# A change to a kernel

A Trainium2 kernel in raw Bass. Each change is traced through the code before it is run; then its result is given, and at the end why.

## The inputs

From the reference program:

~~~python
kernel_name = 'mk_decoder_postln_d1_seqx_r8_6c7853'
~~~

The reference program's inputs, by name, type and shape:

~~~text
x: float32 [32, 64, 256]
ctx_512: float32 [32, 64, 64]
L0_attn_Wq: float32 [256, 256]
L0_attn_bq: float32 [256]
L0_attn_Wk: float32 [256, 256]
L0_attn_bk: float32 [256]
L0_attn_Wv: float32 [256, 256]
L0_attn_bv: float32 [256]
L0_attn_Wo: float32 [256, 256]
L0_attn_bo: float32 [256]
L0_attn_alibi_slopes: float32 [16]
L0_ffn_gate_w: float32 [64, 256]
L0_ffn_w_gate_up: float32 [64, 352, 256]
L0_ffn_w_down: float32 [64, 256, 176]
L0_ffn_ws_gate_up: float32 [704, 256]
L0_ffn_ws_down: float32 [256, 352]
~~~

## The kernel

This version passes the check below. Parts that the changes do not touch are left out, as marked.

~~~python
from contextlib import ExitStack
import concourse.bass as bass
from concourse import mybir
ALU = mybir.AluOpType
ACT = mybir.ActivationFunctionType
AX = mybir.AxisListType.X
F32 = mybir.dt.float32
I32 = mybir.dt.int32
U32 = mybir.dt.uint32
P = 128
D = 256
KC = D // P
B, S = 32, 64
T = B * S
NT = T // P
H, HD = 16, 16
XH, XD, KV = 32, 8, 8
XG = XH // KV
HC = XH // KC
NE, F, TOPK = 64, 176, 6
FH = F // 2
SF = 352
SFC = ((0, 128), (128, 128), (256, 96))
LN_EPS, TOP_EPS = 1e-5, 1e-20
CAP = 30.0
ROW = 272
C_TOK, C_W, C_E = D, D + 1, D + 1 + TOPK
REGION = T + P
PAD_ROW = NE * REGION
NB = 160
WS = 4
WGU, WDN = KC * 2 * F, 2 * D
W_SLOT = WGU + WDN
XS = 4
GROUP = 4
N512 = 512
def wait(eng, sem, value):
    if isinstance(value, int) and value <= 0:
        return
    eng.wait_ge(sem, value)
class Steps:
    def __init__(self, eng, sem, run, total, spare=None):
        self.eng, self.sem, self.base, self.total, self.n = eng, sem, run * total, total, 0
        self.spare = spare
    def then(self, instruction, alone=False):
        self.n += 1
        assert self.n <= self.total
        instruction.then_inc(self.sem, 1)
        self.eng.wait_ge(self.sem, self.base + self.n)
        if alone:
            self.eng.sem_inc(self.spare, 1)
NEWTON = 3
GUESS = 0x5F3759DF
NEWTON_STEPS = 2 + 2 * NEWTON
def newton_steps(g, steps, mv, rstd, tmp, alone):
    v = tmp[:, 0:1]
    steps.then(g.tensor_scalar(v, mv[:, 1:2], LN_EPS, -8192.0 ** 2, ALU.add, ALU.mult), alone)
    steps.then(g.tensor_scalar(rstd.bitcast(I32), v.bitcast(I32), -0.5, float(GUESS - (1 << 30)), ALU.mult, ALU.add), alone)
    for grown in (1, 2, 16):
        steps.then(g.tensor_scalar(tmp[:, 1:2], rstd, rstd, v, ALU.mult, ALU.mult), alone)
        steps.then(g.tensor_scalar(rstd, tmp[:, 1:2], 3.0 * grown ** 2, rstd, ALU.add, ALU.mult), alone)
def decoder(nc, x, xT, ctxT, ctx, wqT, wkT, wvT, woT, bq, bk, bv, bo, slopes, gwT, wgu, wdn, wsgu, wsda, wsdb, out):
    with ExitStack() as stack:
        def sb(name, shape, dt=F32):
            return stack.enter_context(nc.sbuf_tensor(name, shape, dt))
        def sem(name):
            return stack.enter_context(nc.semaphore(name))
        rows_d = nc.dram_tensor("rows_d", [PAD_ROW + P, ROW], F32, kind="Internal").ap()
        acc_d = [nc.dram_tensor(f"acc{q}_d", [T + P, D], F32, kind="Internal").ap() for q in range(XS)]
        tab_d = nc.dram_tensor("tab_d", [8, P], F32, kind="Internal").ap()
        tabi_d = nc.dram_tensor("tabi_d", [8, P], I32, kind="Internal").ap()
        ps = stack.enter_context(nc.psum_tensor("ps", [P, 8, N512], F32))
        x_sb = sb("x_sb", [P, NT, ROW])
        xT_sb = sb("xT_sb", [P, KC, T])
        share = xT_sb[:, :, :].rearrange("p c t -> p (c t)").rearrange("p (i d) -> p i d", i=NT)
        reg_qk = sb("reg_qk", [P, 2 * KC * T])
        qT = reg_qk[:, 0:KC * T].rearrange("p (c t) -> p c t", c=KC)
        kT = reg_qk[:, KC * T:].rearrange("p (c t) -> p c t", c=KC)
        xkey = reg_qk[:, :].rearrange("p (r c h t) -> p r c h t", r=2, c=KC, h=HC)
        NV = NT * H * 2 * (HD + 1)
        reg_v = sb("reg_v", [P, NV])
        v_sb = reg_v[:, :].rearrange("p (i h b e) -> p i h b e", i=NT, h=H, b=2)
        XP = HC * S
        xprob = reg_v[:, 0:4 * XP].rearrange("p (r c n) -> p r c n", r=2, c=KC)
        x2T = reg_v[:, 4 * XP:4 * XP + KC * T].rearrange("p (c t) -> p c t", c=KC)
        NQ = 2 * KC * 8 * P
# ... lines 87 to 90 left out
        def carve(n):
            at[0] += n
            return reg_q[:, at[0] - n:at[0]]
# ... lines 94 to 102 left out
        bias = sb("bias", [P, H, S])
        cbuf = sb("cbuf", [P, 4 * D])
        ctxn, ctxnT = (cbuf[:, q * 2 * D:(q + 1) * 2 * D].rearrange("p (r n) -> p r n", r=2) for q in range(2))
        NXV = 2 * KV * 2 * (XD + 1)
        xvr = cbuf[:, 0:2 * NXV].rearrange("p (r b k n) -> p r b k n", r=2, b=2, k=KV)
        x1r = sb("x1r", [P, 2, D])
        x1T = sb("x1T", [P, 2, KC, P])
        xpT = prob
        xval = sb("xval", [P, B, KV, 2, XD + 1])
        NVR = 2 * H * (HD + 1)
        vbuf = sb("vbuf", [P, 2 * NVR])
        vr = vbuf[:, :].rearrange("p (r h n) -> p r h n", r=2, h=H)
        x2r = vbuf[:, 0:2 * D].rearrange("p (r n) -> p r n", r=2)
        x2Tr = vbuf[:, 2 * D:4 * D].rearrange("p (r c t) -> p r c t", r=2, c=KC)
        res = sb("res", [P, 2, D])
# ... lines 118 to 121 left out
        gw_sb = sb("gw_sb", [P, KC, NE])
# ... lines 123 to 126 left out
        ident, ones, tri = sb("ident", [P, P]), sb("ones", [P, P]), sb("tri", [P, P])
# ... lines 128 to 134 left out
        lstats, lmv, lrs = sb("lstats", [P, 6]), sb("lmv", [P, 2]), sb("lrs", [P, 1])
        ltmp, ltmpi, nblki, wsi = sb("ltmp", [P, 2]), sb("ltmpi", [P, 1], I32), sb("nblki", [P, NE], I32), sb("wsi", [P, 2], I32)
        logit, lmax, lnmax = sb("logit", [P, NE]), sb("lmax", [P, 1]), sb("lnmax", [P, 1])
        pexp, psum, prs, pr = sb("pexp", [P, NE]), sb("psum", [P, 1]), sb("prs", [P, 1]), sb("pr", [P, NE])
        top, topi, topf = sb("top", [P, 8]), sb("topi", [P, 8], U32), sb("topf", [P, 8])
        tsum, trec = sb("tsum", [P, 1]), sb("trec", [P, 1])
        hot = reg_q[:, 0:2 * TOPK * NE].rearrange("p (r k e) -> p r k e", r=2, k=TOPK)
        hpos = reg_q[:, 2 * TOPK * NE:3 * TOPK * NE].rearrange("p (k e) -> p k e", k=TOPK)
        xtmp = reg_q[:, 3 * TOPK * NE:3 * TOPK * NE + D]
        sel, pos, slotf = sb("sel", [P, 2, NE]), sb("pos", [P, NE]), sb("slotf", [P, TOPK])
        slot = sb("slot", [P, NT * 8], I32)
        off = sb("off", [P, NE])
# ... lines 147 to 169 left out
        sc_mm, biased, tanhed, exped, masked = sem("sc_mm"), sem("biased"), sem("tanhed"), sem("exped"), sem("masked")
        pv_mm, ctx_rec, ctx_n, ctx_t, ctx_ev, o_mm, o_res, x1_done = (
            sem(n) for n in ("pv_mm", "ctx_rec", "ctx_n", "ctx_t", "ctx_ev", "o_mm", "o_res", "x1_done"))
        ln_part, ln_stat, ln_steps, ln_rs = (sem(n) for n in ("ln_part", "ln_stat", "ln_steps", "ln_rs"))
        kr_in = [sem("kr_in0"), sem("kr_in1")]
        xz, xk_in, xvr_in = sem("xz"), [sem("xk_in0"), sem("xk_in1")], [sem("xvr_in0"), sem("xvr_in1")]
        x1r_in, x1_t, x1_ev = sem("x1r_in"), sem("x1_t"), sem("x1_ev")
        xs_mm, xs_max, xs_sub, xs_exp, xp_t, xp_ev = (
            sem(n) for n in ("xs_mm", "xs_max", "xs_sub", "xs_exp", "xp_t", "xp_ev"))
        xv_mm, xn_steps, xc_free, x2_done, x2r_in, x2_t, x2_ev, x2T_in = (
            sem(n) for n in ("xv_mm", "xn_steps", "xc_free", "x2_done", "x2r_in", "x2_t", "x2_ev", "x2T_in"))
        lg_mm, lg_in, lg_steps, lg_max, lg_exp, ra_steps, sel_in = (
            sem(n) for n in ("lg_mm", "lg_in", "lg_steps", "lg_max", "lg_exp", "ra_steps", "sel_in"))
        rk_mm, rb_steps, rk_free, slot_in, scat = sem("rk_mm"), sem("rb_steps"), sem("rk_free"), sem("slot_in"), sem("scat")
        tb_cols, tb_t, tb_row, tb_d, tb_in, tb_off, pads, pool_pads = (
            sem(n) for n in ("tb_cols", "tb_t", "tb_row", "tb_d", "tb_in", "tb_off", "pads", "pool_pads"))
        sg_mm, sg_act, sh_in, sd_mm, sd_ev = sem("sg_mm"), sem("sg_act"), sem("sh_in"), sem("sd_mm"), sem("sd_ev")
        w_in, w_ready = [sem(f"w_in{q}") for q in range(WS)], sem("w_ready")
        xg_in = [sem(f"xg_in{q}") for q in range(XS)]
        b_t1, b_xgT, b_gu, b_silu, b_act, b_t2, b_actT, b_dn, b_y, b_meta, b_w = (
# ... lines 190 to 194 left out
        N_PADS = XS * (T + P) // P + 1 + NE // 2
        RA_N, RB_N, XN_N = 8, 3, 3
        block = stack.enter_context(nc.Block())
        def tiles(eng, step, ahead, behind):
            lo = 4
            hi = NT - 2 * ((ahead + 1) // 2)
            for i in range(-ahead, lo):
                step(i, i % 2)
            with eng.Fori(lo // 2, hi // 2) as g:
                for r in range(2):
                    step(g * 2 + r, r)
            for i in range(hi, NT + behind):
                step(i, i % 2)
        def there(i, shift=0):
            return not isinstance(i, int) or 0 <= i + shift < NT
        def half(i, r):
            return (i - r) // 2 if isinstance(i, int) else None
        @block.sync
        def _(sp):
# ... lines 214 to 218 left out
            sp.dma_start(wv_sb[:], wvT).then_inc(l_wv, 16)
            sp.dma_start(bv_sb[:], bv.to_broadcast([P, D])).then_inc(l_wv, 16)
            sp.dma_start(sl_sb[:], slopes.to_broadcast([P, H])).then_inc(l_x, 16)
            sp.dma_start(x_sb[:, :, 0:D], x).then_inc(l_x, 16)
            sp.dma_start(bo_sb[:], bo.to_broadcast([P, D])).then_inc(l_x, 16)
            sp.dma_start(wo_sb[:], woT).then_inc(l_wo, 16)
            for q in range(2):
                sp.dma_start(ctx_st[q * S:(q + 1) * S, :], ctx).then_inc(l_ctx, 16)
            sp.dma_start(gw_sb[:], gwT).then_inc(l_late, 16)
            sp.dma_start(wsgu_sb[:], wsgu).then_inc(l_late, 16)
            sp.dma_start(wsd_sb[:, 0:2, :], wsda).then_inc(l_late, 16)
# ... lines 230 to 238 left out
            def q_tile(i, r, n):
                wait(sp, sc_mm, i - 1)
                for h in range(8):
                    p = slice(HD * h, HD * (h + 1))
                    sp.dma_start(qdiag[p, r, :, h, :], qT[p, :, bass.ds(i * P, P)]).then_inc(qd_in[r], 16)
# ... lines 244 to 251 left out
            def key_tile(i, r):
                if not (isinstance(i, int) and i < 2):
                    sp.wait_ge(xs_mm, (i - 1) * KC)
                for h in range(HC):
                    sp.dma_start(xkey[XD * h:XD * (h + 1), r, :, h, :],
                                 key_rows[h // XG, :, :, bass.ds(i * P, P)]).then_inc(xk_in[r], 16)
# ... lines 258 to 262 left out
            def weights(e, q):
                w = wring[:, q * W_SLOT:(q + 1) * W_SLOT]
                sp.dma_start(w[:, 0:WGU], wgu[bass.ds(e, 1), :, :].rearrange("e p n -> (e p) n")).then_inc(w_in[q], 16)
                sp.dma_start(w[0:FH, WGU:], wdn[bass.ds(e, 1), :, :].rearrange("e p n -> (e p) n")).then_inc(w_in[q], 16)
# ... lines 267 to 295 left out
            def acc_tile(i, q):
                wait(sp, f_sum, i - XS + 1)
                for a in range(XS):
                    sp.dma_start(accl[:, q, a, :], acc_d[a][bass.ds(i * P, P), :]).then_inc(ac_in[q], 16)
# ... lines 300 to 305 left out
        def _(pool):
# ... lines 307 to 329 left out
            for q in range(2):
                p = slice(q * S, (q + 1) * S)
                g.memset(xval[p, :, :, q, XD:XD + 1], 1.0).then_inc(c_pool, 1)
                g.tensor_copy(xval[p, :, :, q, 0:XD],
                              ctx_st[p, :].rearrange("p (b k d) -> p b k d", b=B, k=KV)).then_inc(xinit, 1)
# ... lines 335 to 338 left out
            def key_tile(i, r):
                if not (isinstance(i, int) and i < 2):
                    pool.wait_ge(sc_mm, i - 1)
                    pool.sem_inc(pool_waited, 1)
                pool.dma_start(kTr[:, r, :, :], kT[:, :, bass.ds(i * P, P)]).then_inc(kr_in[r], 16)
            def value_tile(i, r):
                if not (isinstance(i, int) and i < 2):
                    pool.wait_ge(pv_mm, i - 1)
                    pool.sem_inc(pool_waited, 1)
                pool.dma_start(vr[:, r, :, :], v_sb[:, bass.ds(i, 1), :, :, :].rearrange("p i h b e -> p (i h) (b e)")).then_inc(vr_in[r], 16)
            def norm(n):
                pool.wait_ge(ln_stat, n + 1)
                alone = not isinstance(n, int)
                if alone:
                    pool.sem_inc(pool_waited, 1)
                newton_steps(g, Steps(pool, ln_steps, n, NEWTON_STEPS, pool_waited), lmv[:], lrs[:], ltmp[:], alone)
                pool.sem_inc(ln_rs, 1)
            def self_step(i, r):
                if there(i, 2):
                    key_tile(i + 2, r)
                if there(i, -1):
                    norm(i - 1)
                if there(i, 2):
                    value_tile(i + 2, r)
            tiles(pool, self_step, 2, 1)
            def cross_values(i):
                if i >= 2:
                    pool.wait_ge(xv_mm, (i - 1) * KC)
                pool.dma_start(xvr[:, i % 2, :, :, :].rearrange("p b k n -> p b (k n)"),
                               xval[:, 2 * i:2 * i + 2, :, :, :].rearrange("p b k q e -> p b (k q e)")).then_inc(xvr_in[i % 2], 16)
            def step(i):
                if there(i, 1):
                    cross_values(i + 1)
                if there(i, 2):
                    j = i + 2
                    pool.wait_ge(x1_done, j + 1)
                    wait(pool, x1_t, j - 1)
                    g.tensor_copy(x1r[:, j % 2, :], x_sb[:, j, 0:D]).then_inc(x1r_in, 1)
                if there(i):
                    norm(NT + i)
                    pool.wait_ge(x2_done, i + 1)
                    wait(pool, x2_t, i - 1)
                    g.tensor_copy(x2r[:, i % 2, :], x_sb[:, i, 0:D]).then_inc(x2r_in, 1)
                if there(i, -1):
                    j = i - 1
                    pool.wait_ge(x2_ev, j + 1)
                    g.tensor_copy(x2T[:, :, j * P:(j + 1) * P], x2Tr[:, j % 2, :, :]).then_inc(x2T_in, 1)
                if there(i, -2):
                    j = i - 2
                    pool.wait_ge(slot_in, j + 1)
                    for k in range(TOPK):
                        g.indirect_dma_start(
                            out=rows_d[:, :],
                            out_offset=bass.IndirectOffsetOnAxis(ap=slot[:, 8 * j + k:8 * j + k + 1], axis=0),
                            in_=x_sb[:, j, :], in_offset=None).then_inc(scat, 16)
            pool.wait_ge(o_mm, NT)
            for i in range(-2, NT + 2):
                step(i)
            pool.wait_ge(tb_off, 1)
            with pool.Fori(NE // 2, NE) as e:
                at_row = pool.value_load(offi[0:1, bass.ds(e, 1)], min_val=0, max_val=PAD_ROW)
                pool.dma_start(rows_d[bass.ds(at_row, P), :], pad[:]).then_inc(pool_pads, 16)
            pool.wait_ge(pads, 16 * N_PADS)
            def add_block(n, q):
                pool.wait_ge(b_y, n * XS + q + 1)
                wait(pool, added[q], n * 16)
                pool.sem_inc(pool_waited, 1)
                g.indirect_dma_start(
                    out=acc_d[q][:, :], out_offset=bass.IndirectOffsetOnAxis(ap=toks[:, q:q + 1], axis=0),
                    in_=y_sb[:, q, :], in_offset=None, compute_op=ALU.add).then_inc(added[q], 16)
# ... lines 409 to 414 left out
        def _(sc):
            a = nc.scalar
            sc.wait_ge(l_wqk, 64)
            for n in range(T // N512):
                for m in range(2 * KC):
# ... lines 420 to 422 left out
                    a.activation(dst[:, c, n * N512:(n + 1) * N512], ps[:, m, :], ACT.Identity,
                                 bias=b[:, c:c + 1]).then_inc(qk_ev, 1)
            def self_step(i, r):
                if there(i, -1):
                    j = i - 1
                    sc.wait_ge(ctx_t, j + 1)
                    wait(sc, o_mm, j - 1)
                    a.activation(ctxnT[:, 1 - r, :].rearrange("p (q b s) -> p b q s", q=2, b=2),
                                 ps[:, 6, 0:D].rearrange("p (b q s) -> p b q s", b=2, q=2), ACT.Copy).then_inc(ctx_ev, 1)
                if there(i, 1):
                    j = i + 1
# ... lines 434 to 436 left out
                    sc.wait_ge(tanhed, j + 1)
                    a.activation(prob[:, 1 - r, :], prob[:, 1 - r, :], ACT.Exp, scale=CAP).then_inc(exped, 1)
            tiles(sc, self_step, 1, 1)
            def cross_exp(i, r, c):
                sc.wait_ge(xs_sub, i * KC + c + 1)
                a.activation(xprob[:, r, c, :], xprob[:, r, c, :], ACT.Exp, scale=XD ** -0.5).then_inc(xs_exp, 1)
            def cross_evict(i, c):
                sc.wait_ge(xp_t, i * KC + c + 1)
                if not (isinstance(i, int) and i == 0):
                    sc.wait_ge(xv_mm, (i - 1) * KC + c + 1)
                a.activation(xpT[:, c, :].rearrange("p (a n) -> p a n", a=2), ps[:, 4:6, :], ACT.Copy).then_inc(xp_ev, 1)
            def cross_step(i, r):
                if there(i, 1):
                    cross_exp(i + 1, 1 - r, 0)
                if there(i, -1):
                    j = i - 1
                    sc.wait_ge(x2_t, j + 1)
                    wait(sc, x2T_in, j - 1)
                    wait(sc, lg_mm, j - 1)
                    a.activation(x2Tr[:, 1 - r, :, :].rearrange("p c t -> p (c t)"), ps[:, 7, 0:D], ACT.Copy).then_inc(x2_ev, 1)
                if there(i):
                    cross_evict(i, 0)
                if there(i, 1):
                    cross_exp(i + 1, 1 - r, 1)
                if there(i):
                    cross_evict(i, 1)
                if there(i, 2):
                    j = i + 2
                    sc.wait_ge(x1_t, j + 1)
                    if not (isinstance(i, int) and i < 0):
                        sc.wait_ge(xs_mm, (j - 1) * KC)
                    a.activation(x1T[:, r, :, :].rearrange("p c t -> p (c t)"), ps[:, 7, 0:D], ACT.Copy).then_inc(x1_ev, 1)
                if there(i, -1):
                    j = i - 1
                    sc.wait_ge(lg_max, j + 1)
                    a.activation(pexp[:], logit[:], ACT.Exp, bias=lnmax[:, 0:1], accum_out=psum[:]).then_inc(lg_exp, 1)
            tiles(sc, cross_step, 2, 2)
            with sc.Fori(0, T // N512) as n:
                for f in range(3):
                    m, q = SFC[f][1], f % 2
                    sc.wait_ge(sg_mm, n * 3 + (f + 1))
                    if f >= 2:
                        sc.wait_ge(sh_in, n * 3 + (f - 1))
                    a.activation(sgate[0:m, q, :], ps[0:m, 2 * q, :], ACT.Silu).then_inc(sg_act, 1)
            sc.wait_ge(tb_in, 32)
            sc.wait_ge(scat, 16 * TOPK * NT)
            sc.wait_ge(pads, 16 * N_PADS)
            sc.wait_ge(pool_pads, 16 * (NE // 2))
            sc.wait_ge(sc_mm, NT)
            def rows_in(b, q):
                at_row = sc.value_load(tab[0:1, bass.ds(b + 2 * P, 1)], min_val=0, max_val=PAD_ROW)
                if not (isinstance(b, int) and b < XS):
                    sc.wait_ge(b_t1, b - XS + 1)
                    sc.wait_ge(b_meta, (b - XS) * 3 + 3)
                sc.dma_start(xg[:, q, :], rows_d[bass.ds(at_row, P), :]).then_inc(xg_in[q], 16)
            for b in range(XS):
                rows_in(b, b)
            def block_step(b, r, q, first=False, more=True, rows=True):
                if not first:
                    sc.wait_ge(b_t2, b + 1)
                    wait(sc, b_dn, b)
                    a.activation(actT[0:FH, r, :], ps[0:FH, 4 + r, 0:2 * P], ACT.Copy).then_inc(b_actT, 1)
                if more:
                    sc.wait_ge(b_gu, b + 2)
                    wait(sc, b_act, b)
                    a.activation(gate[:, 1 - r, :], ps[:, 2 + (1 - r), 0:F], ACT.Silu).then_inc(b_silu, 1)
                if rows and not first:
                    rows_in(b + XS, q)
# ... lines 505 to 512 left out
            def out_tile(g, q):
                i = g * XS + q
                sc.wait_ge(f_stat, g * 2 + 2)
                wait(sc, stored[q], g * 16)
                a.activation(outr[:, q, :], share[:, bass.ds(i, 1), :].rearrange("p i d -> p (i d)"), ACT.Identity,
                             bias=fnm[:, bass.ds(i, 1)], scale=frs[:, bass.ds(i, 1)]).then_inc(f_out, 1)
                sc.wait_ge(f_out, i + 1)
                sc.dma_start(out[:, bass.ds(i, 1), :].rearrange("p i d -> p (i d)"), outr[:, q, :]).then_inc(stored[q], 16)
# ... lines 521 to 528 left out
        def _(pe):
# ... lines 530 to 555 left out
            def self_step(i, r):
                if there(i, -1):
                    j, q = i - 1, 1 - r
                    pe.wait_ge(ctx_n, j + 1)
                    wait(pe, ctx_ev, j)
                    for b in range(2):
                        last = pe.transpose(ps[:, 6, b * P:(b + 1) * P], ctxn[:, q, b * P:(b + 1) * P], ident[:])
                    last.then_inc(ctx_t, 1)
                if there(i, 1):
                    j, q = i + 1, 1 - r
                    pe.wait_ge(qd_in[q], ((j - q) // 2 + 1) * 128 if isinstance(j, int) else (j - q) * 64 + 128)
                    pe.wait_ge(kr_in[q], ((j - q) // 2 + 1) * 16 if isinstance(j, int) else (j - q) * 8 + 16)
                    wait(pe, biased, j - 1)
                    for c in range(KC):
                        for b in range(2):
# ... lines 571 to 573 left out
                if there(i, -1):
                    j, q = i - 1, 1 - r
                    pe.wait_ge(ctx_ev, j + 1)
                    wait(pe, o_res, j)
                    for q2 in range(2):
                        last = mm(ps[:, 7, 0:D], ctxnT[:, q, q2 * P:(q2 + 1) * P], wo_sb[:, q2, :],
                                  start=(q2 == 0), stop=(q2 == 1))
                    last.then_inc(o_mm, 1)
                if there(i):
                    pe.wait_ge(vr_in[r], ((i - r) // 2 + 1) * 16 if isinstance(i, int) else (i - r) * 8 + 16)
                    pe.wait_ge(masked, i + 1)
                    wait(pe, ctx_n, i - 1)
                    for h in range(H):
                        last = mm(ps[(h % 2) * S:(h % 2 + 1) * S, 4 + r, (h // 2) * 34:(h // 2 + 1) * 34],
# ... lines 588 to 592 left out
            pe.wait_ge(o_res, NT)
            pe.wait_ge(xinit, 4)
            pe.wait_ge(l_late, 64)
            def scores(i, r, c):
                if c == 0:
                    pe.wait_ge(xk_in[r], ((i - r) // 2 + 1) * 256 if isinstance(i, int) else (i - r) * 128 + 256)
                    pe.wait_ge(x1_ev, i + 1)
                if not (isinstance(i, int) and i == 0):
                    pe.wait_ge(xs_sub, (i - 1) * KC + c + 1)
                for b in range(2):
                    t = slice(b * S, (b + 1) * S)
                    for q in range(2):
                        last = mm(ps[t, 2 * c + q, :], x1T[:, r, c, t], xkey[:, r, c, 8 * q:8 * (q + 1), t],
                                  start=True, stop=True)
                last.then_inc(xs_mm, 1)
            def turn(i, r, c):
                pe.wait_ge(xs_exp, i * KC + c + 1)
                if not (isinstance(i, int) and i == 0 and c == 0):
                    pe.wait_ge(xp_ev, i * KC + c)
                for n in range(8):
                    last = pe.transpose(ps[:, 4 + n // 4, (n % 4) * P:(n % 4 + 1) * P],
                                        xprob[:, r, c, n * P:(n + 1) * P], ident[:])
                last.then_inc(xp_t, 1)
            def values(i, r, c):
                pe.wait_ge(xp_ev, i * KC + c + 1)
                if c == 0:
                    wait(pe, xc_free, i)
                    pe.wait_ge(xvr_in[r], ((i - r) // 2 + 1) * 16 if isinstance(i, int) else (i - r) * 8 + 16)
                for n in range(8):
                    for b in range(2):
                        k = c * (KV // KC) + n // 2
                        last = mm(ps[b * S:(b + 1) * S, 6, (8 * c + n) * 18:(8 * c + n + 1) * 18],
                                  xpT[:, c, n * P + b * S:n * P + (b + 1) * S],
                                  xvr[:, r, b, k, :],
                                  start=True, stop=True)
                last.then_inc(xv_mm, 1)
            def cross_step(i, r):
                if there(i, 1):
                    scores(i + 1, 1 - r, 0)
                if there(i, -1):
                    j = i - 1
                    pe.wait_ge(x2r_in, j + 1)
                    wait(pe, rk_free, i - 2)
                    wait(pe, x1_ev, i + 2 if not isinstance(i, int) else min(i + 2, NT))
                    for c in range(KC):
                        last = pe.transpose(ps[:, 7, c * P:(c + 1) * P], x2r[:, 1 - r, c * P:(c + 1) * P], ident[:])
                    last.then_inc(x2_t, 1)
                if there(i):
                    turn(i, r, 0)
                if there(i, 1):
                    scores(i + 1, 1 - r, 1)
                if there(i, -1):
                    j = i - 1
                    pe.wait_ge(x2_ev, j + 1)
                    for c in range(KC):
                        last = mm(ps[:, 7, 0:NE], x2Tr[:, 1 - r, c, :], gw_sb[:, c, :], start=(c == 0), stop=(c == KC - 1))
                    last.then_inc(lg_mm, 1)
                if there(i):
                    values(i, r, 0)
                    turn(i, r, 1)
                if there(i, 2):
                    j = i + 2
                    pe.wait_ge(x1r_in, j + 1)
                    wait(pe, lg_in, i)
                    if isinstance(i, int) and i < 1:
                        wait(pe, x1_ev, i + 2)
                    for c in range(KC):
                        last = pe.transpose(ps[:, 7, c * P:(c + 1) * P], x1r[:, r, c * P:(c + 1) * P], ident[:])
                    last.then_inc(x1_t, 1)
                if there(i):
                    values(i, r, 1)
                if there(i, -2):
                    pe.wait_ge(sel_in, i - 1)
                    if there(i, 2):
                        pe.wait_ge(x1_ev, i + 3)
                    elif there(i, -1):
                        pe.wait_ge(lg_in, i)
                    else:
                        pe.wait_ge(rk_free, i - 2)
                    mm(ps[:, 7, 0:NE], tri[:], sel[:, r, :], start=True, stop=True)
                    mm(ps[:, 7, NE:2 * NE], ones[:], sel[:, r, :], start=True, stop=True).then_inc(rk_mm, 1)
            tiles(pe, cross_step, 2, 2)
            pe.wait_ge(tb_cols, 1)
            pe.transpose(ps[0:8, 7, 0:P], cols[:, 0:8], ident[:]).then_inc(tb_t, 1)
            pe.wait_ge(x2T_in, NT)
            pe.wait_ge(xs_sub, KC * NT)
            with pe.Fori(0, T // N512) as n:
                for f in range(3):
                    f0, m = SFC[f]
                    q = f % 2
# ... lines 683 to 702 left out
            def turn_rows(b, r, q, n):
                pe.wait_ge(xg_in[q], n * 16 + 16)
                for c in range(KC):
                    last = pe.transpose(ps[:, r, c * P:(c + 1) * P], xg[:, q, c * P:(c + 1) * P], ident[:])
                last.then_inc(b_t1, 1)
            def weights_at(b):
                return pe.value_load(tab[0:1, bass.ds(b + 4 * P, 1)], min_val=0, max_val=WS - 1)
            def gate_up(b, r, w_slot):
                pe.wait_ge(b_xgT, b + 1)
                for c in range(KC):
                    last = mm(ps[:, 2 + r, 0:2 * F], xgT[:, r, c * P:(c + 1) * P],
                              wring[:, bass.ds(w_slot * W_SLOT + c * 2 * F, 2 * F)], start=(c == 0), stop=(c == KC - 1))
                last.then_inc(b_gu, 1)
            def block_step(b, r, q, n, w_slot, ahead2=True, ahead1=True):
                next_slot = weights_at(b + 1) if ahead1 else None
                pe.wait_ge(b_act, b + 1)
# ... lines 719 to 745 left out
        def _(ve):
# ... lines 747 to 765 left out
            N_CON = con.n
# ... lines 767 to 776 left out
            def self_step(i, r):
# ... lines 778 to 781 left out
                if there(i, 1):
                    j, q = i + 1, 1 - r
                    ve.wait_ge(sc_mm, j + 1)
                    wait(ve, pv_mm, j - 1)
                    v.tensor_tensor(prob[:, q, :].rearrange("p (c n) -> p c n", c=KC), ps[:, 2 * q:2 * q + 2, :],
                                    bias[:].rearrange("p (c h) s -> p c (h s)", c=KC), ALU.add).then_inc(biased, 1)
                if there(i, -2):
                    j = i - 2
                    ve.wait_ge(ln_rs, j + 1)
                    v.tensor_scalar(x_sb[:, bass.ds(j, 1), 0:D].rearrange("p i d -> p (i d)"), res[:, 0, :],
                                    lmv[:, 0:1], lrs[:, 0:1], ALU.subtract, ALU.mult).then_inc(x1_done, 1)
                    ve.wait_ge(x1_done, j + 1)
                if there(i, -1):
                    j = i - 1
                    ve.wait_ge(o_mm, j + 1)
                    row = x_sb[:, bass.ds(j, 1), 0:D].rearrange("p i d -> p (i d)")
                    v.tensor_tensor(res[:, 0, :], ps[:, 7, 0:D], row, ALU.add).then_inc(o_res, 1)
                    ve.wait_ge(o_res, j + 1)
                    ve.sem_inc(waited, 1)
                    v.bn_stats(lstats[:], res[:, 0, :]).then_inc(ln_part, 1)
                    ve.wait_ge(ln_part, j + 1)
                    ve.sem_inc(waited, 1)
                    v.bn_aggr(lmv[:], lstats[:]).then_inc(ln_stat, 1)
                if there(i):
                    ve.wait_ge(pv_mm, i + 1)
                    wait(ve, ctx_t, i - 1)
                    cp = ps[:, 4 + r, 0:8 * 34].rearrange("p (j b e) -> p j b e", j=8, b=2)
                    v.reciprocal(crec[:, r, :, :], cp[:, :, :, HD:HD + 1].rearrange("p j b e -> p j (b e)")).then_inc(ctx_rec, 1)
                    ve.wait_ge(ctx_rec, i + 1)
                    v.tensor_tensor(ctxn[:, r, :].rearrange("p (b j e) -> p j b e", b=2, j=8), cp[:, :, :, 0:HD],
                                    crec[:, r, :, :].unsqueeze(3).to_broadcast([P, 8, 2, HD]), ALU.mult).then_inc(ctx_n, 1)
            tiles(ve, self_step, 1, 2)
            for q in range(2):
# ... lines 815 to 817 left out
            def softmax_in(i, r, c):
                ve.wait_ge(xs_mm, i * KC + c + 1)
                if not (isinstance(i, int) and i < 2):
                    ve.wait_ge(xp_t, (i - 2) * KC + c + 1)
                wait(ve, xs_sub, i * KC + (c - 1))
                s = ps[:, 2 * c:2 * c + 2, :].rearrange("p a (h t) -> p (a h) t", t=S)
                v.tensor_reduce(xmax[:, c, :], s, AX, ALU.max).then_inc(xs_max, 1)
                ve.wait_ge(xs_max, i * KC + c + 1)
                v.tensor_tensor(xprob[:, r, c, :].rearrange("p (h t) -> p h t", t=S), s,
                                xmax[:, c, :].unsqueeze(2).to_broadcast([P, HC, S]), ALU.subtract).then_inc(xs_sub, 1)
            def cross_step(i, r):
                if there(i, 1):
                    softmax_in(i + 1, 1 - r, 0)
                if there(i, 1):
                    softmax_in(i + 1, 1 - r, 1)
                if there(i, -1):
                    j = i - 1
                    ve.wait_ge(lg_mm, j + 1)
                    wait(ve, lg_exp, j)
                    v.tensor_copy(logit[:], ps[:, 7, 0:NE]).then_inc(lg_in, 1)
                    ve.wait_ge(lg_in, j + 1)
                    v.tensor_reduce(lmax[:], logit[:], AX, ALU.max).then_inc(lg_steps, 1)
                    ve.wait_ge(lg_steps, j + 1)
                    v.tensor_scalar(lnmax[:], lmax[:], -1.0, None, ALU.mult).then_inc(lg_max, 1)
                if there(i, -1):
                    j = i - 1
                    st = Steps(ve, ra_steps, j, RA_N, waited)
                    ve.wait_ge(lg_exp, j + 1)
                    extra = bass.ds(j, 1)
                    st.then(v.reciprocal(prs[:], psum[:]))
# ... lines 848 to 857 left out
                    v.tensor_scalar(x_sb[:, extra, C_W:C_W + TOPK].rearrange("p i d -> p (i d)"), top[:, 0:TOPK],
                                    trec[:, 0:1], None, ALU.mult).then_inc(row_in, 1)
                    ve.wait_ge(row_in, j + 1)
                    v.tensor_reduce(sel[:, 1 - r, :], hot[:, 1 - r, :, :].rearrange("p k e -> p e k"), AX,
                                    ALU.add).then_inc(sel_in, 1)
                if there(i):
                    ve.wait_ge(xv_mm, i * KC + KC)
                    st = Steps(ve, xn_steps, i, XN_N, waited)
                    cx = ps[:, 6, 0:XH * (XD + 1)].rearrange("p (h e) -> p h e", h=XH)
                    row = x_sb[:, bass.ds(i, 1), 0:D].rearrange("p i d -> p (i d)")
                    st.then(v.reciprocal(xrec[:], cx[:, :, XD:XD + 1].rearrange("p h e -> p (h e)")))
                    v.tensor_tensor(xtmp.rearrange("p (h e) -> p h e", h=XH), cx[:, :, 0:XD],
                                    xrec[:].unsqueeze(2).to_broadcast([P, XH, XD]), ALU.mult).then_inc(xc_free, 1)
                    ve.wait_ge(xc_free, i + 1)
                    st.then(v.tensor_tensor(res[:, 1, :], xtmp, row, ALU.add), alone=True)
                    st.then(v.bn_stats(lstats[:], res[:, 1, :]), alone=True)
                    v.bn_aggr(lmv[:], lstats[:]).then_inc(ln_stat, 1)
                if there(i, -2):
                    j = i - 2
                    ve.wait_ge(rk_mm, j + 1)
                    st = Steps(ve, rb_steps, j, RB_N)
                    st.then(v.tensor_tensor(pos[:], ps[:, 7, 0:NE], off[:], ALU.add))
                    v.tensor_tensor(off[:], off[:], ps[:, 7, NE:2 * NE], ALU.add).then_inc(rk_free, 1)
                    ve.wait_ge(rk_free, j + 1)
                    st.then(v.tensor_tensor(hpos, hot[:, r, :, :], pos[:].unsqueeze(1).to_broadcast([P, TOPK, NE]), ALU.mult))
                    st.then(v.tensor_reduce(slotf[:], hpos, AX, ALU.add))
                    v.tensor_copy(slot[:, bass.ds(j * 8, TOPK)], slotf[:]).then_inc(slot_in, 1)
                if there(i):
                    ve.wait_ge(ln_rs, i + (NT + 1))
                    ve.wait_ge(x1r_in, min(i + 1, NT) if isinstance(i, int) else i + 1)
                    v.tensor_scalar(x_sb[:, bass.ds(i, 1), 0:D].rearrange("p i d -> p (i d)"), res[:, 1, :],
                                    lmv[:, 0:1], lrs[:, 0:1], ALU.subtract, ALU.mult).then_inc(x2_done, 1)
                    ve.wait_ge(x2_done, i + 1)
            tiles(ve, cross_step, 2, 2)
            t = Steps(ve, c_dve, 0, 200)
            t.n = N_CON
            t.then(v.tensor_copy(offi, off[0:1, :]))
            ve.sem_inc(tb_off, 1)
            t.then(v.tensor_tensor(nblk, off[:], eo[:], ALU.subtract))
            t.then(v.tensor_scalar(nblk, nblk, float(P - 1), None, ALU.add))
            t.then(v.tensor_copy(nblki[:], nblk))
            t.then(v.tensor_scalar(nblki[:], nblki[:], P.bit_length() - 1, None, ALU.arith_shift_right))
# ... lines 900 to 923 left out
                t.then(v.tensor_reduce(cols[:, 2 + c:3 + c], inb, AX, ALU.add))
                t.then(v.tensor_scalar(w6[:, c:c + 1], bcol, float(P), float(-PAD_ROW), ALU.mult, ALU.add))
                t.then(v.scalar_tensor_tensor(cols[:, 2 + c:3 + c], w6[:, c:c + 1], ns[:, c:c + 1],
                                              cols[:, 2 + c:3 + c], ALU.mult, ALU.add))
                t.then(v.tensor_scalar(cols[:, 2 + c:3 + c], cols[:, 2 + c:3 + c], float(PAD_ROW), None, ALU.add))
            ve.sem_inc(tb_cols, 1)
            ve.wait_ge(tb_t, 1)
            v.tensor_copy(tcol, ps[0:8, 7, 0:P]).then_inc(tb_row, 1)
            v.tensor_copy(tcoli, ps[0:8, 7, 0:P]).then_inc(tb_row, 1)
            with ve.Fori(0, T // N512) as n:
                for f in range(3):
                    m, q = SFC[f][1], f % 2
                    ve.wait_ge(sg_act, n * 3 + (f + 1))
                    v.tensor_tensor(shid[0:m, f, :], sgate[0:m, q, :], ps[0:m, 2 * q + 1, :], ALU.mult).then_inc(sh_in, 1)
                for j in range(GROUP):
                    ve.wait_ge(sd_mm, n * GROUP + (j + 1))
                    v.tensor_tensor(share[:, bass.ds(n * GROUP + j, 1), :].rearrange("p i d -> p (i d)"),
                                    ps[:, 4 + j % 2, 0:D],
                                    x_sb[:, bass.ds(n * GROUP + j, 1), 0:D].rearrange("p i d -> p (i d)"),
                                    ALU.add).then_inc(sd_ev, 1)
            ve.wait_ge(tb_in, 32)
            def copy_rows(b, r):
                ready = ve.value_load(tab[0:1, bass.ds(b + 6 * P, 1)], min_val=1, max_val=NE)
                ve.wait_ge(w_ready, ready)
                ve.wait_ge(b_t1, b + 1)
                v.tensor_copy(xgT[:, r, :], ps[:, r, 0:D]).then_inc(b_xgT, 1)
            def multiply(b, r):
                ve.wait_ge(b_silu, b + 1)
                if not isinstance(b, int) or b >= 2:
                    ve.wait_ge(b_t2, b - 1)
                v.tensor_tensor(act[:, r, :], gate[:, r, :], ps[:, 2 + r, F:2 * F], ALU.mult).then_inc(b_act, 1)
            def block_step(b, r, q, n, ahead2=True, ahead1=True):
                if ahead2:
                    copy_rows(b + 2, r)
                ve.wait_ge(xg_in[q], n * 16 + 16)
                wait(ve, added[q], n * 16)
                v.tensor_copy(toks[:, q:q + 1], xg[:, q, C_TOK:C_TOK + 1].bitcast(I32)).then_inc(b_meta, 1)
                v.scalar_tensor_tensor(w6[:], xg[:, q, C_E:C_E + TOPK], ebc[:, bass.ds(b, 1)],
                                       xg[:, q, C_W:C_W + TOPK], ALU.is_equal, ALU.mult).then_inc(b_meta, 1)
                ve.wait_ge(b_meta, b * 3 + 2)
                v.tensor_reduce(wcol[:, r:r + 1], w6[:], AX, ALU.add).then_inc(b_meta, 1)
                if ahead1:
                    multiply(b + 1, 1 - r)
                ve.wait_ge(b_meta, b * 3 + 3)
                ve.wait_ge(b_dn, b + 2)
                v.tensor_scalar(y_sb[:, q, :], ps[:, 6 + r, 0:D], wcol[:, r:r + 1], None, ALU.mult).then_inc(b_y, 1)
            copy_rows(0, 0)
            copy_rows(1, 1)
# ... lines 972 to 1011 left out
_INS = ["x", "xT", "ctxT", "ctx", "wqT", "wkT", "wvT", "woT", "bq", "bk", "bv", "bo", "slopes", "gwT", "wgu", "wdn",
        "wsgu", "wsda", "wsdb"]
def kernel(x, ctx_512, L0_attn_Wq, L0_attn_bq, L0_attn_Wk, L0_attn_bk, L0_attn_Wv, L0_attn_bv, L0_attn_Wo, L0_attn_bo,
# ... lines 1015 to 1041 left out
    for name in _INS:
        a = np.ascontiguousarray(laid[name])
        arrays[f"in_{name}"] = a
        args.append(nc.dram_tensor(f"in_{name}", a.shape, mybir.dt.from_np(a.dtype), kind="ExternalInput").ap())
    args.append(nc.dram_tensor("out_dram", (P, NT, D), F32, kind="ExternalOutput").ap())
# ... lines 1047 to 1050 left out
~~~

## The check

Each version is built for the chip and then run in the instruction-level simulator with its race detector on. The run must end, and the outputs must be finite and agree with the reference within bounds. A version can fail by a data race, a semaphore race, a deadlock, NaN or inf, wrong values, a read of memory that it has not written, or a refusal by the build. The simulator fills memory that was never written with NaN and refuses most reads of bytes that still belong to an earlier tile.

## Change 1, to the kernel above

~~~diff
--- before.py
+++ after.py
@@ -70,6 +70,7 @@
         tab_d = nc.dram_tensor("tab_d", [8, P], F32, kind="Internal").ap()
         tabi_d = nc.dram_tensor("tabi_d", [8, P], I32, kind="Internal").ap()
         ps = stack.enter_context(nc.psum_tensor("ps", [P, 8, N512], F32))
+        xT_ps, rk_ps, lg_ps = ps[:, 7, 0:D], ps[:, 7, 0:2 * NE], ps[:, 7, 0:NE]
         x_sb = sb("x_sb", [P, NT, ROW])
         xT_sb = sb("xT_sb", [P, KC, T])
         share = xT_sb[:, :, :].rearrange("p c t -> p (c t)").rearrange("p (i d) -> p i d", i=NT)
@@ -176,8 +177,8 @@
         x1r_in, x1_t, x1_ev = sem("x1r_in"), sem("x1_t"), sem("x1_ev")
         xs_mm, xs_max, xs_sub, xs_exp, xp_t, xp_ev = (
             sem(n) for n in ("xs_mm", "xs_max", "xs_sub", "xs_exp", "xp_t", "xp_ev"))
-        xv_mm, xn_steps, xc_free, x2_done, x2r_in, x2_t, x2_ev, x2T_in = (
-            sem(n) for n in ("xv_mm", "xn_steps", "xc_free", "x2_done", "x2r_in", "x2_t", "x2_ev", "x2T_in"))
+        xv_mm, xn_steps, xc_free, x2_done, x2r_out, x2_t, x2_ev, x2T_in = (
+            sem(n) for n in ("xv_mm", "xn_steps", "xc_free", "x2_done", "x2r_out", "x2_t", "x2_ev", "x2T_in"))
         lg_mm, lg_in, lg_steps, lg_max, lg_exp, ra_steps, sel_in = (
             sem(n) for n in ("lg_mm", "lg_in", "lg_steps", "lg_max", "lg_exp", "ra_steps", "sel_in"))
         rk_mm, rb_steps, rk_free, slot_in, scat = sem("rk_mm"), sem("rb_steps"), sem("rk_free"), sem("slot_in"), sem("scat")
@@ -374,23 +375,23 @@
                     pool.wait_ge(x1_done, j + 1)
                     wait(pool, x1_t, j - 1)
                     g.tensor_copy(x1r[:, j % 2, :], x_sb[:, j, 0:D]).then_inc(x1r_in, 1)
-                if there(i):
-                    norm(NT + i)
-                    pool.wait_ge(x2_done, i + 1)
-                    wait(pool, x2_t, i - 1)
-                    g.tensor_copy(x2r[:, i % 2, :], x_sb[:, i, 0:D]).then_inc(x2r_in, 1)
                 if there(i, -1):
                     j = i - 1
+                    pool.wait_ge(x2_done, j + 1)
+                    g.tensor_copy(x_sb[:, j, 0:D], x2r[:, j % 2, :]).then_inc(x2r_out, 1)
                     pool.wait_ge(x2_ev, j + 1)
                     g.tensor_copy(x2T[:, :, j * P:(j + 1) * P], x2Tr[:, j % 2, :, :]).then_inc(x2T_in, 1)
                 if there(i, -2):
                     j = i - 2
                     pool.wait_ge(slot_in, j + 1)
+                    pool.wait_ge(x2r_out, j + 1)
                     for k in range(TOPK):
                         g.indirect_dma_start(
                             out=rows_d[:, :],
                             out_offset=bass.IndirectOffsetOnAxis(ap=slot[:, 8 * j + k:8 * j + k + 1], axis=0),
                             in_=x_sb[:, j, :], in_offset=None).then_inc(scat, 16)
+                if there(i):
+                    norm(NT + i)
             pool.wait_ge(o_mm, NT)
             for i in range(-2, NT + 2):
                 step(i)
@@ -446,6 +447,14 @@
                     sc.wait_ge(xv_mm, (i - 1) * KC + c + 1)
                 a.activation(xpT[:, c, :].rearrange("p (a n) -> p a n", a=2), ps[:, 4:6, :], ACT.Copy).then_inc(xp_ev, 1)
             def cross_step(i, r):
+                if there(i, 2):
+                    j = i + 2
+                    sc.wait_ge(x1_t, j + 1)
+                    if not (isinstance(i, int) and i < 0):
+                        sc.wait_ge(xs_mm, j * KC - KC)
+                    a.activation(x1T[:, r, :, :].rearrange("p c t -> p (c t)"), xT_ps, ACT.Copy).then_inc(x1_ev, 1)
+                if there(i):
+                    cross_evict(i, 0)
                 if there(i, 1):
                     cross_exp(i + 1, 1 - r, 0)
                 if there(i, -1):
@@ -453,19 +462,11 @@
                     sc.wait_ge(x2_t, j + 1)
                     wait(sc, x2T_in, j - 1)
                     wait(sc, lg_mm, j - 1)
-                    a.activation(x2Tr[:, 1 - r, :, :].rearrange("p c t -> p (c t)"), ps[:, 7, 0:D], ACT.Copy).then_inc(x2_ev, 1)
-                if there(i):
-                    cross_evict(i, 0)
+                    a.activation(x2Tr[:, 1 - r, :, :].rearrange("p c t -> p (c t)"), xT_ps, ACT.Copy).then_inc(x2_ev, 1)
                 if there(i, 1):
                     cross_exp(i + 1, 1 - r, 1)
                 if there(i):
                     cross_evict(i, 1)
-                if there(i, 2):
-                    j = i + 2
-                    sc.wait_ge(x1_t, j + 1)
-                    if not (isinstance(i, int) and i < 0):
-                        sc.wait_ge(xs_mm, (j - 1) * KC)
-                    a.activation(x1T[:, r, :, :].rearrange("p c t -> p (c t)"), ps[:, 7, 0:D], ACT.Copy).then_inc(x1_ev, 1)
                 if there(i, -1):
                     j = i - 1
                     sc.wait_ge(lg_max, j + 1)
@@ -599,9 +600,9 @@
                     pe.wait_ge(x1_ev, i + 1)
                 if not (isinstance(i, int) and i == 0):
                     pe.wait_ge(xs_sub, (i - 1) * KC + c + 1)
-                for b in range(2):
-                    t = slice(b * S, (b + 1) * S)
-                    for q in range(2):
+                for q in range(2):
+                    for b in range(2):
+                        t = slice(b * S, (b + 1) * S)
                         last = mm(ps[t, 2 * c + q, :], x1T[:, r, c, t], xkey[:, r, c, 8 * q:8 * (q + 1), t],
                                   start=True, stop=True)
                 last.then_inc(xs_mm, 1)
@@ -629,48 +630,47 @@
             def cross_step(i, r):
                 if there(i, 1):
                     scores(i + 1, 1 - r, 0)
-                if there(i, -1):
-                    j = i - 1
-                    pe.wait_ge(x2r_in, j + 1)
-                    wait(pe, rk_free, i - 2)
-                    wait(pe, x1_ev, i + 2 if not isinstance(i, int) else min(i + 2, NT))
-                    for c in range(KC):
-                        last = pe.transpose(ps[:, 7, c * P:(c + 1) * P], x2r[:, 1 - r, c * P:(c + 1) * P], ident[:])
-                    last.then_inc(x2_t, 1)
-                if there(i):
-                    turn(i, r, 0)
-                if there(i, 1):
-                    scores(i + 1, 1 - r, 1)
-                if there(i, -1):
-                    j = i - 1
-                    pe.wait_ge(x2_ev, j + 1)
-                    for c in range(KC):
-                        last = mm(ps[:, 7, 0:NE], x2Tr[:, 1 - r, c, :], gw_sb[:, c, :], start=(c == 0), stop=(c == KC - 1))
-                    last.then_inc(lg_mm, 1)
-                if there(i):
-                    values(i, r, 0)
-                    turn(i, r, 1)
                 if there(i, 2):
                     j = i + 2
                     pe.wait_ge(x1r_in, j + 1)
-                    wait(pe, lg_in, i)
-                    if isinstance(i, int) and i < 1:
-                        wait(pe, x1_ev, i + 2)
+                    if there(i, -2):
+                        pe.wait_ge(lg_in, i - 1)
+                    else:
+                        wait(pe, x1_ev, j)
                     for c in range(KC):
-                        last = pe.transpose(ps[:, 7, c * P:(c + 1) * P], x1r[:, r, c * P:(c + 1) * P], ident[:])
+                        last = pe.transpose(xT_ps[:, c * P:(c + 1) * P], x1r[:, r, c * P:(c + 1) * P], ident[:])
                     last.then_inc(x1_t, 1)
                 if there(i):
-                    values(i, r, 1)
+                    turn(i, r, 0)
                 if there(i, -2):
                     pe.wait_ge(sel_in, i - 1)
                     if there(i, 2):
                         pe.wait_ge(x1_ev, i + 3)
-                    elif there(i, -1):
-                        pe.wait_ge(lg_in, i)
                     else:
-                        pe.wait_ge(rk_free, i - 2)
-                    mm(ps[:, 7, 0:NE], tri[:], sel[:, r, :], start=True, stop=True)
-                    mm(ps[:, 7, NE:2 * NE], ones[:], sel[:, r, :], start=True, stop=True).then_inc(rk_mm, 1)
+                        pe.wait_ge(lg_in, i - 1)
+                    mm(rk_ps[:, 0:NE], tri[:], sel[:, r, :], start=True, stop=True)
+                    mm(rk_ps[:, NE:2 * NE], ones[:], sel[:, r, :], start=True, stop=True).then_inc(rk_mm, 1)
+                if there(i, 1):
+                    scores(i + 1, 1 - r, 1)
+                if there(i, -1):
+                    pe.wait_ge(x2_done, i)
+                    if there(i, -2):
+                        pe.wait_ge(rk_free, i - 1)
+                    elif there(i, 2):
+                        pe.wait_ge(x1_ev, i + 3)
+                    for c in range(KC):
+                        last = pe.transpose(xT_ps[:, c * P:(c + 1) * P], x2r[:, 1 - r, c * P:(c + 1) * P], ident[:])
+                    last.then_inc(x2_t, 1)
+                if there(i):
+                    values(i, r, 0)
+                    turn(i, r, 1)
+                if there(i, -1):
+                    pe.wait_ge(x2_ev, i)
+                    for c in range(KC):
+                        last = mm(lg_ps, x2Tr[:, 1 - r, c, :], gw_sb[:, c, :], start=(c == 0), stop=(c == KC - 1))
+                    last.then_inc(lg_mm, 1)
+                if there(i):
+                    values(i, r, 1)
             tiles(pe, cross_step, 2, 2)
             pe.wait_ge(tb_cols, 1)
             pe.transpose(ps[0:8, 7, 0:P], cols[:, 0:8], ident[:]).then_inc(tb_t, 1)
@@ -828,13 +828,32 @@
             def cross_step(i, r):
                 if there(i, 1):
                     softmax_in(i + 1, 1 - r, 0)
+                if there(i, -1):
+                    j = i - 1
+                    ve.wait_ge(ln_rs, j + (NT + 1))
+                    wait(ve, x2_t, j - 1)
+                    wait(ve, x2r_out, j - 1)
+                    v.tensor_scalar(x2r[:, 1 - r, :], res[:, 1, :], lmv[:, 0:1], lrs[:, 0:1],
+                                    ALU.subtract, ALU.mult).then_inc(x2_done, 1)
+                    ve.wait_ge(x2_done, j + 1)
+                if there(i, -2):
+                    j = i - 2
+                    ve.wait_ge(rk_mm, j + 1)
+                    ranks = Steps(ve, rb_steps, j, RB_N)
+                    ranks.then(v.tensor_tensor(pos[:], rk_ps[:, 0:NE], off[:], ALU.add))
+                    v.tensor_tensor(off[:], off[:], rk_ps[:, NE:2 * NE], ALU.add).then_inc(rk_free, 1)
+                    ve.wait_ge(rk_free, j + 1)
                 if there(i, 1):
                     softmax_in(i + 1, 1 - r, 1)
+                if there(i, -2):
+                    ranks.then(v.tensor_tensor(hpos, hot[:, r, :, :], pos[:].unsqueeze(1).to_broadcast([P, TOPK, NE]), ALU.mult))
+                    ranks.then(v.tensor_reduce(slotf[:], hpos, AX, ALU.add))
+                    v.tensor_copy(slot[:, bass.ds(j * 8, TOPK)], slotf[:]).then_inc(slot_in, 1)
                 if there(i, -1):
                     j = i - 1
                     ve.wait_ge(lg_mm, j + 1)
                     wait(ve, lg_exp, j)
-                    v.tensor_copy(logit[:], ps[:, 7, 0:NE]).then_inc(lg_in, 1)
+                    v.tensor_copy(logit[:], lg_ps).then_inc(lg_in, 1)
                     ve.wait_ge(lg_in, j + 1)
                     v.tensor_reduce(lmax[:], logit[:], AX, ALU.max).then_inc(lg_steps, 1)
                     ve.wait_ge(lg_steps, j + 1)
@@ -872,22 +891,6 @@
                     st.then(v.tensor_tensor(res[:, 1, :], xtmp, row, ALU.add), alone=True)
                     st.then(v.bn_stats(lstats[:], res[:, 1, :]), alone=True)
                     v.bn_aggr(lmv[:], lstats[:]).then_inc(ln_stat, 1)
-                if there(i, -2):
-                    j = i - 2
-                    ve.wait_ge(rk_mm, j + 1)
-                    st = Steps(ve, rb_steps, j, RB_N)
-                    st.then(v.tensor_tensor(pos[:], ps[:, 7, 0:NE], off[:], ALU.add))
-                    v.tensor_tensor(off[:], off[:], ps[:, 7, NE:2 * NE], ALU.add).then_inc(rk_free, 1)
-                    ve.wait_ge(rk_free, j + 1)
-                    st.then(v.tensor_tensor(hpos, hot[:, r, :, :], pos[:].unsqueeze(1).to_broadcast([P, TOPK, NE]), ALU.mult))
-                    st.then(v.tensor_reduce(slotf[:], hpos, AX, ALU.add))
-                    v.tensor_copy(slot[:, bass.ds(j * 8, TOPK)], slotf[:]).then_inc(slot_in, 1)
-                if there(i):
-                    ve.wait_ge(ln_rs, i + (NT + 1))
-                    ve.wait_ge(x1r_in, min(i + 1, NT) if isinstance(i, int) else i + 1)
-                    v.tensor_scalar(x_sb[:, bass.ds(i, 1), 0:D].rearrange("p i d -> p (i d)"), res[:, 1, :],
-                                    lmv[:, 0:1], lrs[:, 0:1], ALU.subtract, ALU.mult).then_inc(x2_done, 1)
-                    ve.wait_ge(x2_done, i + 1)
             tiles(ve, cross_step, 2, 2)
             t = Steps(ve, c_dve, 0, 200)
             t.n = N_CON
@@ -930,6 +933,7 @@
             ve.wait_ge(tb_t, 1)
             v.tensor_copy(tcol, ps[0:8, 7, 0:P]).then_inc(tb_row, 1)
             v.tensor_copy(tcoli, ps[0:8, 7, 0:P]).then_inc(tb_row, 1)
+            ve.wait_ge(x2r_out, NT)
             with ve.Fori(0, T // N512) as n:
                 for f in range(3):
                     m, q = SFC[f][1], f % 2
~~~

### Trace

1. The diff, in order.
 - Aliases `xT_ps`, `rk_ps`, `lg_ps` over PSUM bank 7.
 - Semaphore `x2r_in` becomes `x2r_out`.
 - Pool: the x1-to-x2r copy goes. A copy x2r -> `x_sb` is added, the scatter waits `x2r_out`, and `norm(NT+i)` moves last.
 - ACT: the x1T eviction and `cross_evict(i,0)` move to the front.
 - PE: `scores` swaps its b/q loops. The bank 7 users are reordered with new waits.
 - DVE: the normalise step runs one trip later into `x2r`. Ranks are split around `softmax_in(i+1,·,1)`.
 - DVE: `ve.wait_ge(x2r_out, NT)` before the shared expert.

2. New operands. `ps[:, 7, 0:D]` is an AP. Slicing an AP again already occurs with `cp[:, :, :, 0:HD]`. GpSimd touches `x2r`, `x_sb`, `x2Tr` and `x2T`, all SBUF. The DVE write to `x2r` takes an SBUF tensor and two [P,1] fp32 scalars. All are legal. Name check: each printed use of `x2r_in` is removed with its wait. Part of PE's and DVE's text is left out.

3. Bank 7 on PE. `tiles(pe, cross_step, 2, 2)` runs i=-2..3, Fori 4..13, then 14..17. Order in a trip: x1 transpose (tile i+2), ranks (i-2), x2 transpose (i-1), logits (i-1).
 - i=-2: x1 tile 0. The last user is the o projection, closed by `pe.wait_ge(o_res, NT)`.
 - i=-1, 0: `wait(pe, x1_ev, j)`, values 1 and 2, meaning the previous x1 has been evicted.
 - i=1: x1 tile 3 waits x1_ev>=3. x2 tile 0 takes the `elif` and waits x1_ev>=4. Logits 0 wait x2_ev>=1.
 - i=2: x1 tile 4 waits lg_in>=1, so logits 0 are out. Rank 0 waits x1_ev>=5, x2 tile 1 waits rk_free>=1, logits 1 wait x2_ev>=2.
 - i=8: lg_in>=7, x1_ev>=11, rk_free>=7, x2_ev>=8, each the count of the preceding user.
 - i=14: no x1. Rank 12 waits lg_in>=13 (logits 12 were the last user), x2 tile 13 waits rk_free>=13.
 - i=16: rank 14, lg_in>=15, x2 tile 15, rk_free>=15. i=17: rank 15 waits lg_in>=16.
 The `rk_free` increment sits on the second DVE read, after `ranks.then` has waited on the first. Every handover in bank 7 is guarded, so no PSUM collision remains between engines there.

4. Do the swapped loops in `scores` matter? Each matmul writes a separate bank and 64-partition half with `start=True`. Halves are different quadrants, so one's clearing of bits leaves the other. The last matmul carries the increment, and the Trainium skill's tensor engine page says matmuls complete in program order. Nothing changes in value.

5. x1T slots. ACT writes x1T[r] for tile i+2 after `xs_mm >= j*KC - KC`. At i=0 that is 2 and at i=8 it is 18, which is both halves of tile i scored. `scores(i+1,·,0)` waits x1_ev>=i+2, produced in ACT trip i-1. Sound.

6. x2r: is a slot rewritten while Pool or PE still reads it? At i=8 DVE writes tile 7 in slot 1, last held by tile 5. `wait(ve, x2_t, j-1)` is 6, tile 5 transposed, and `x2r_out` 6 is tile 5 copied. The first write at i=1 aliases `vbuf`: DVE waited `pv_mm` up to NT in `self_step`, and PE waited `vr_in` before those matmuls, so the DMA writes and reads are over. PE reads after x2_done>=i, Pool after x2_done>=j+1. Tile and parity agree (`1 - r` on DVE and PE, `j % 2` on Pool).

7. `x_sb` row j. Old protection against overwriting before x1r was copied was DVE's `x1r_in` wait, now gone. The writer is now Pool, which copied x1r in its step j-2. PE's `x1r_in` wait, x1_t, x1_ev, scores, values and x2_done chain back to it as well. DVE's residual read of `row` is completed by `st.then`, ahead of bn_stats and x2_done. Router columns lie outside 0:D. The scatter waits both slot_in>=j+1 and x2r_out>=j+1, and DVE's shared expert read waits x2r_out>=16. No open reader is visible.

8. Statistics. Normalise for tile i-1 now follows `bn_aggr` by a trip. Are `res[:,1]`, `lmv`, `lrs` overwritten first? Within DVE trip i the normalise comes early and is closed by `ve.wait_ge(x2_done, j+1)`. The next write of `res` or `lmv` is later in that trip. Pool writes lrs for tile i only after ln_stat>=NT+i+1, which follows. The wait ln_rs>=j+NT+1 matches `norm(NT+j)`.

9. Ranks split. `j` is i-2 in the first block and `softmax_in` has its own scope, so the second block still sees i-2. `hot[:, r]` was filled in trip i-1, while the router of trip i fills `1 - r` afterwards. `pos` is waited. Three `then` calls match RB_N=3. `sel[:, 1-r]` is rewritten in trip i after rk_mm>=i-1, which covers its old reader, tile i-3.

10. Deadlock trial at trip 8.
 - PE scores(9,0): x1_ev>=10 from ACT trip 7, xs_sub>=17 from DVE trip 7.
 - PE x1 tile 10: x1r_in>=11 from Pool step 8, which needs `norm(NT+7)` at the end of step 7, which needs DVE's ln_stat of trip 7, which needs values(7,1). All lie in trip 7.
 - ACT evicts x1 10, PE turn(8,0), ACT evict(8,0).
 - PE rank 6: sel_in>=7 from DVE trip 7, before its values part. x1_ev>=11 is met.
 - DVE: softmax(9,0), ln_rs>=NT+8, x2_done=8, rk_mm>=7, then rk_free.
 - PE scores(9,1), x2 tile 7. ACT exp(9,0), then x2 eviction with x2T_in>=6 from Pool step 6 and lg_mm>=6.
 - PE values(8,0), turn(8,1), logits 7. DVE softmax(9,1), ACT exp(9,1), evict(8,1), PE values(8,1).
 - DVE slots, logits copy, lg_max; ACT pexp; router; attention normalise waits xv_mm>=18.
 - Pool: x2_done>=8, x2_ev>=8, slot_in>=7, then norm.
 No arrow points forward. Start: Pool step 0 makes x1r 2 before blocking in norm(NT), and PE's trip 0 needs only that. End: i=16 copies tile 15, i=17 scatters it; Pool's range(-2, 18) covers both.

11. Semaphore values: each changed semaphore has one incrementing engine, and every wait is a cumulative count. Other waits inside left-out lines cannot be checked.

12. Weighing. The riskiest new access is Pool's write of x2 into `x_sb[:, j, 0:D]`. It is closed by `pool.wait_ge(x2_done, j + 1)` before it and by the `x2r_out` waits after it. Bank 7's reordering closes at the first, middle and last trips. The forecast is that the version passes, with the left-out lines as the residual risk.

Verdict before the run: it passes the check (chance of passing: 87 in 100).

### Result

The version passed the check.

## Why change 1 passed

A near version failed with a data race:

~~~text
PsumBankConflict: PSUM bank conflict (core 0): PE WRITE(ps) and the earlier DVE READ(ps) both use PSUM bank 6, partitions 0-31, and nothing orders them: the earlier instruction is DVE instruction #193 and engine PE is only synchronized with DVE instructions through #192.
Prior Instruction I-4707 : DVE TensorCopy wait:S[lg_mm]>=1 out=[dt.float32@logit_set:[[64, 128], [1, 64]]] in=[dt.float32@ps_set+3360:[[4096, 128], [1, 64]]]  update:S[lg_in]++1
[cut]
~~~

From that version to this one (the hunks that bear on the fault; 5 others are left out):

~~~diff
--- before.py
+++ after.py
@@ -17,5 +17,4 @@
 XH, XD, KV = 32, 8, 8
 XG = XH // KV
-XCTX = XH * (XD + 1)
 HC = XH // KC
 NE, F, TOPK = 64, 176, 6
@@ -72,6 +71,5 @@
         tabi_d = nc.dram_tensor("tabi_d", [8, P], I32, kind="Internal").ap()
         ps = stack.enter_context(nc.psum_tensor("ps", [P, 8, N512], F32))
-        x1T_ps, x2T_ps = ps[:, 7, 0:D], ps[:, 7, D:2 * D]
-        lg_ps, rk_ps = ps[:, 6, XCTX:XCTX + NE], ps[:, 6, XCTX + NE:XCTX + 3 * NE]
+        xT_ps, rk_ps, lg_ps = ps[:, 7, 0:D], ps[:, 7, 0:2 * NE], ps[:, 7, 0:NE]
         x_sb = sb("x_sb", [P, NT, ROW])
         xT_sb = sb("xT_sb", [P, KC, T])
@@ -633,12 +631,34 @@
                 if there(i, 1):
                     scores(i + 1, 1 - r, 0)
+                if there(i, 2):
+                    j = i + 2
+                    pe.wait_ge(x1r_in, j + 1)
+                    if there(i, -2):
+                        pe.wait_ge(lg_in, i - 1)
+                    else:
+                        wait(pe, x1_ev, j)
+                    for c in range(KC):
+                        last = pe.transpose(xT_ps[:, c * P:(c + 1) * P], x1r[:, r, c * P:(c + 1) * P], ident[:])
+                    last.then_inc(x1_t, 1)
                 if there(i):
                     turn(i, r, 0)
+                if there(i, -2):
+                    pe.wait_ge(sel_in, i - 1)
+                    if there(i, 2):
+                        pe.wait_ge(x1_ev, i + 3)
+                    else:
+                        pe.wait_ge(lg_in, i - 1)
+                    mm(rk_ps[:, 0:NE], tri[:], sel[:, r, :], start=True, stop=True)
+                    mm(rk_ps[:, NE:2 * NE], ones[:], sel[:, r, :], start=True, stop=True).then_inc(rk_mm, 1)
                 if there(i, 1):
                     scores(i + 1, 1 - r, 1)
                 if there(i, -1):
                     pe.wait_ge(x2_done, i)
+                    if there(i, -2):
+                        pe.wait_ge(rk_free, i - 1)
+                    elif there(i, 2):
+                        pe.wait_ge(x1_ev, i + 3)
                     for c in range(KC):
-                        last = pe.transpose(x2T_ps[:, c * P:(c + 1) * P], x2r[:, 1 - r, c * P:(c + 1) * P], ident[:])
+                        last = pe.transpose(xT_ps[:, c * P:(c + 1) * P], x2r[:, 1 - r, c * P:(c + 1) * P], ident[:])
                     last.then_inc(x2_t, 1)
                 if there(i):
@@ -647,22 +667,9 @@
                 if there(i, -1):
                     pe.wait_ge(x2_ev, i)
-                    wait(pe, lg_in, i - 1)
                     for c in range(KC):
                         last = mm(lg_ps, x2Tr[:, 1 - r, c, :], gw_sb[:, c, :], start=(c == 0), stop=(c == KC - 1))
                     last.then_inc(lg_mm, 1)
-                if there(i, 2):
-                    j = i + 2
-                    pe.wait_ge(x1r_in, j + 1)
-                    wait(pe, x1_ev, j)
-                    for c in range(KC):
-                        last = pe.transpose(x1T_ps[:, c * P:(c + 1) * P], x1r[:, r, c * P:(c + 1) * P], ident[:])
-                    last.then_inc(x1_t, 1)
                 if there(i):
                     values(i, r, 1)
-                if there(i, -2):
-                    pe.wait_ge(sel_in, i - 1)
-                    wait(pe, rk_free, i - 2)
-                    mm(rk_ps[:, 0:NE], tri[:], sel[:, r, :], start=True, stop=True)
-                    mm(rk_ps[:, NE:2 * NE], ones[:], sel[:, r, :], start=True, stop=True).then_inc(rk_mm, 1)
             tiles(pe, cross_step, 2, 2)
             pe.wait_ge(tb_cols, 1)
~~~

The logits read is where this reordering could most easily have broken. `v.tensor_copy(logit[:], lg_ps)` must finish before PE next writes that bank.

In this version `lg_ps` is `ps[:, 7, 0:NE]`. PE's next use of bank 7 after the logits matmuls is the next trip's x1 transpose, behind `pe.wait_ge(lg_in, i - 1)`: trip 2 waits for 1, trip 8 for 7. From trip 14, with no x1 left, the rank matmuls carry the same wait. `values(i, r, 1)` follows the logits at once, but writes bank 6.

The near version put `lg_ps` in bank 6, from column 288, beside the 288 context columns. The message's offset 3360 is 6 * 512 + 288, and `wait:S[lg_mm]>=1` is tile 0's logits. Its only `lg_in` wait on PE, `wait(pe, lg_in, i - 1)`, stood before the matmuls. The unordered PE write is cut from the message. Likely it is `values(1, 1, 1)`, PE's next bank 6 write, which waits on `xp_ev` only.

The deciding rule is in the PSUM page and the message: engines must be ordered by bank and quadrant, so disjoint columns do not help.

On a chip. No chip run of this version is shown, and a pass in the simulator leaves that open.

The trace in hindsight. The forecast was right. Step 3 decided it, and its counts at trips 1, 2, 8, 14, 16 and 17 recount correctly.

Step 1, "x1-to-x2r copy goes": the removed copy waited `x2_done` and moved x2 from `x_sb` into `x2r`.

Step 10, "PE's trip 0 needs only that": trip 0 also needs `xvr_in[0]` at 16, from Pool's step -1, `cross_values(0)`. It is issued earlier, so no cycle arises.

Step 9's statement on where `hot` is filled rests on left-out lines, as do possible users behind step 11. The pass settles those doubts for the simulator only. Step 3 did not remark that `values(i, r, 1)` writes with no `lg_in` wait and is safe by its bank.

To carry over. When small PSUM results are moved between banks or PE blocks reordered, list for each bank the next PE write after every DVE or ACT read, and find the wait that covers that read; disjoint columns of the same bank and quadrant do not replace it.
